# Finer scheduling of the per-group layer epilogues: turn position of the close message groups, steps of update, gcn3 and last, and the lead of the own-block subtraction

A Trainium2 kernel in raw Bass, reviewed for correctness before it was run.

## The reference

~~~python
import numpy as np
import jax
import jax.numpy as jnp
def _softmax(x, axis=-1):
    return jax.nn.softmax(x, axis=axis)
def _gelu(x):
    return jax.nn.gelu(x, approximate=True)
def _silu(x):
    return jax.nn.silu(x)
def _sigmoid(x):
    return jax.nn.sigmoid(x)
def _layernorm(x, axis=-1, eps=1e-05):
    m = jnp.mean(x, axis=axis, keepdims=True)
    v = jnp.var(x, axis=axis, keepdims=True)
    return (x - m) / jnp.sqrt(v + eps)
def _scatter_add(tgt, idx, src, axis=0):
    return tgt.at[idx].add(src)
def _segment_sum(src, seg, n):
    return jax.ops.segment_sum(src, seg, n)
kernel_name = 'mk_gnn_preln_d4_gnn_r8_20fe96'
def setup_inputs(seed: int=0):
    np.random.seed(seed)
    _w = jnp.asarray
    def _rec_inputs():
        import jax
        import jax.numpy as jnp
        _gk = jax.random.key(seed)
        x = -0.000202 + 1 * jax.random.normal(jax.random.fold_in(_gk, 1), (6250, 128), jnp.float32)
        _s = jax.random.randint(jax.random.fold_in(_gk, 2), (50000,), 0, 6250, jnp.int32)
        _d = jax.random.randint(jax.random.fold_in(_gk, 3), (50000,), 0, 6250, jnp.int32)
        _loop = jnp.arange(6250, dtype=jnp.int32)
        src = jnp.concatenate([_s, _d, _loop])
        dst = jnp.concatenate([_d, _s, _loop])
        _o = jnp.argsort(dst, stable=True)
        src = src[_o]
        dst = dst[_o]
        return (x, src, dst)
    x, src, dst = _rec_inputs()
    def _L0_gnn_setup():
        import jax, jax.numpy as jnp
        import numpy as np
        N_NODES = 6250
        N_EDGES = 100000
        IN_CH = 128
        OUT_CH = 128
        MLP_HID = 64
        key = jax.random.key(seed)
        ks = jax.random.split(key, 8)
        x = jax.random.normal(ks[0], (N_NODES, IN_CH), dtype=jnp.float32)
        edge_index = jax.random.randint(ks[1], (2, N_EDGES), 0, N_NODES, dtype=jnp.int64)
        s1 = 1.0 / np.sqrt(2 * IN_CH)
        mlp_w1 = jax.random.uniform(ks[2], (2 * IN_CH, MLP_HID), jnp.float32, -s1, s1)
        mlp_b1 = jax.random.uniform(ks[3], (MLP_HID,), jnp.float32, -s1, s1)
        s2 = 1.0 / np.sqrt(MLP_HID)
        mlp_w2 = jax.random.uniform(ks[4], (MLP_HID, 1), jnp.float32, -s2, s2)
        mlp_b2 = jax.random.uniform(ks[5], (1,), jnp.float32, -s2, s2)
        s3 = 1.0 / np.sqrt(IN_CH)
        conv_w = jax.random.uniform(ks[6], (IN_CH, OUT_CH), jnp.float32, -s3, s3)
        conv_b = jnp.zeros((OUT_CH,), jnp.float32)
        return {'x': x, 'edge_index': edge_index, 'mlp_w1': mlp_w1, 'mlp_b1': mlp_b1, 'mlp_w2': mlp_w2, 'mlp_b2': mlp_b2, 'conv_w': conv_w, 'conv_b': conv_b}
    _L0_gnn_all = _L0_gnn_setup()
    _L0_gnn_in = {k: v for k, v in _L0_gnn_all.items() if k in ('mlp_w1', 'mlp_b1', 'mlp_w2', 'mlp_b2', 'conv_w', 'conv_b')}
    del _L0_gnn_all
    def _L1_gnn_setup():
        import jax, jax.numpy as jnp
        import numpy as np
        N_NODES = 6250
        N_EDGES = 100000
        IN_CH = 128
        HID_CH = 256
        OUT_CH = 128
        def _gcn_norm(edge_index, num_nodes):
            loop = jnp.arange(num_nodes, dtype=edge_index.dtype)
            src = jnp.concatenate([edge_index[0], loop])
            dst = jnp.concatenate([edge_index[1], loop])
            deg = jax.ops.segment_sum(jnp.ones_like(dst, dtype=jnp.float32), dst, num_segments=num_nodes)
            dis = jnp.where(deg > 0, jax.lax.rsqrt(deg), 0.0)
            norm = dis[src] * dis[dst]
            return (src, dst, norm)
        def _gcn_conv(x, W, b, src, dst, norm, num_nodes):
            h = x @ W
            msg = h[src] * norm[:, None]
            out = jax.ops.segment_sum(msg, dst, num_segments=num_nodes)
            return out + b
        key = jax.random.key(seed)
        ks = jax.random.split(key, 8)
        x = jax.random.normal(ks[0], (N_NODES, IN_CH), dtype=jnp.float32)
        edge_index = jax.random.randint(ks[1], (2, N_EDGES), 0, N_NODES, dtype=jnp.int64)
        batch = jnp.zeros((N_NODES,), dtype=jnp.int64)
        W1 = jax.random.normal(ks[2], (IN_CH, HID_CH), dtype=jnp.float32) / np.sqrt(IN_CH)
        b1 = jnp.zeros((HID_CH,), dtype=jnp.float32)
        W2 = jax.random.normal(ks[3], (HID_CH, OUT_CH), dtype=jnp.float32) / np.sqrt(HID_CH)
        b2 = jnp.zeros((OUT_CH,), dtype=jnp.float32)
        return {'x': x, 'edge_index': edge_index, 'batch': batch, 'W1': W1, 'b1': b1, 'W2': W2, 'b2': b2}
    _L1_gnn_all = _L1_gnn_setup()
    _L1_gnn_in = {k: v for k, v in _L1_gnn_all.items() if k in ('W1', 'b1', 'W2', 'b2')}
    del _L1_gnn_all
    def _L2_gnn_setup():
        import jax, jax.numpy as jnp
        import numpy as np
        N_NODES = 12500
        N_EDGES = 75000
        D = 128
        H = 256
        key = jax.random.key(seed)
        ks = jax.random.split(key, 8)
        nodes = jax.random.normal(ks[0], (N_NODES, D), dtype=jnp.float32)
        senders = jax.random.randint(ks[1], (N_EDGES,), 0, N_NODES)
        receivers = jax.random.randint(ks[2], (N_EDGES,), 0, N_NODES)
        s = 0.05
        return {'nodes': nodes, 'senders': senders, 'receivers': receivers, 'Wm1': jax.random.normal(ks[3], (D, H), dtype=jnp.float32) * s, 'bm1': jnp.zeros((H,), dtype=jnp.float32), 'Wm2': jax.random.normal(ks[4], (H, D), dtype=jnp.float32) * s, 'bm2': jnp.zeros((D,), dtype=jnp.float32), 'Wn1': jax.random.normal(ks[5], (2 * D, H), dtype=jnp.float32) * s, 'bn1': jnp.zeros((H,), dtype=jnp.float32), 'Wn2': jax.random.normal(ks[6], (H, D), dtype=jnp.float32) * s, 'bn2': jnp.zeros((D,), dtype=jnp.float32)}
    _L2_gnn_all = _L2_gnn_setup()
    _L2_gnn_in = {k: v for k, v in _L2_gnn_all.items() if k in ('Wm1', 'bm1', 'Wm2', 'bm2', 'Wn1', 'bn1', 'Wn2', 'bn2')}
    del _L2_gnn_all
    def _L3_gnn_setup():
        import jax, jax.numpy as jnp
        import numpy as np
        N_NODES = 12500
        N_EDGES = 200000
        D_IN = 128
        D_HID = 128
        D_OUT = 128
        def _gcn_norm(edge_index, n_nodes):
            loop = jnp.arange(n_nodes, dtype=edge_index.dtype)
            src = jnp.concatenate([edge_index[0], loop])
            dst = jnp.concatenate([edge_index[1], loop])
            deg = jax.ops.segment_sum(jnp.ones_like(dst, dtype=jnp.float32), dst, num_segments=n_nodes)
            dinv = jnp.where(deg > 0, jax.lax.rsqrt(deg), 0.0)
            norm = dinv[src] * dinv[dst]
            return (src, dst, norm)
        def _gcn_conv(x, W, b, src, dst, norm, n_nodes):
            h = x @ W
            msg = h[src] * norm[:, None]
            out = jax.ops.segment_sum(msg, dst, num_segments=n_nodes)
            return out + b
        key = jax.random.key(seed)
        ks = jax.random.split(key, 8)
        x = jax.random.normal(ks[0], (N_NODES, D_IN), dtype=jnp.float32)
        edge_index = jax.random.randint(ks[1], (2, N_EDGES), 0, N_NODES, dtype=jnp.int64)
        def glorot(k, fan_in, fan_out):
            s = jnp.sqrt(6.0 / (fan_in + fan_out)).astype(jnp.float32)
            return jax.random.uniform(k, (fan_in, fan_out), jnp.float32, -s, s)
        return {'x': x, 'edge_index': edge_index, 'W0': glorot(ks[2], D_IN, D_HID), 'b0': jnp.zeros((D_HID,), jnp.float32), 'W1': glorot(ks[3], D_HID, D_HID), 'b1': jnp.zeros((D_HID,), jnp.float32), 'W2': glorot(ks[4], D_HID, D_OUT), 'b2': jnp.zeros((D_OUT,), jnp.float32)}
    _L3_gnn_all = _L3_gnn_setup()
    _L3_gnn_in = {k: v for k, v in _L3_gnn_all.items() if k in ('W0', 'b0', 'W1', 'b1', 'W2', 'b2')}
    del _L3_gnn_all
    return {'x': x, 'src': src, 'dst': dst, 'L0_gnn_mlp_w1': _L0_gnn_in['mlp_w1'], 'L0_gnn_mlp_b1': _L0_gnn_in['mlp_b1'], 'L0_gnn_mlp_w2': _L0_gnn_in['mlp_w2'], 'L0_gnn_mlp_b2': _L0_gnn_in['mlp_b2'], 'L0_gnn_conv_w': _L0_gnn_in['conv_w'], 'L0_gnn_conv_b': _L0_gnn_in['conv_b'], 'L1_gnn_W1': _L1_gnn_in['W1'], 'L1_gnn_b1': _L1_gnn_in['b1'], 'L1_gnn_W2': _L1_gnn_in['W2'], 'L1_gnn_b2': _L1_gnn_in['b2'], 'L2_gnn_Wm1': _L2_gnn_in['Wm1'], 'L2_gnn_bm1': _L2_gnn_in['bm1'], 'L2_gnn_Wm2': _L2_gnn_in['Wm2'], 'L2_gnn_bm2': _L2_gnn_in['bm2'], 'L2_gnn_Wn1': _L2_gnn_in['Wn1'], 'L2_gnn_bn1': _L2_gnn_in['bn1'], 'L2_gnn_Wn2': _L2_gnn_in['Wn2'], 'L2_gnn_bn2': _L2_gnn_in['bn2'], 'L3_gnn_W0': _L3_gnn_in['W0'], 'L3_gnn_b0': _L3_gnn_in['b0'], 'L3_gnn_W1': _L3_gnn_in['W1'], 'L3_gnn_b1': _L3_gnn_in['b1'], 'L3_gnn_W2': _L3_gnn_in['W2'], 'L3_gnn_b2': _L3_gnn_in['b2']}
def reference(x, src, dst, L0_gnn_mlp_w1, L0_gnn_mlp_b1, L0_gnn_mlp_w2, L0_gnn_mlp_b2, L0_gnn_conv_w, L0_gnn_conv_b, L1_gnn_W1, L1_gnn_b1, L1_gnn_W2, L1_gnn_b2, L2_gnn_Wm1, L2_gnn_bm1, L2_gnn_Wm2, L2_gnn_bm2, L2_gnn_Wn1, L2_gnn_bn1, L2_gnn_Wn2, L2_gnn_bn2, L3_gnn_W0, L3_gnn_b0, L3_gnn_W1, L3_gnn_b1, L3_gnn_W2, L3_gnn_b2):
    import jax
    import jax.numpy as jnp
    def _L0_gnn_ref(x, edge_index, mlp_w1, mlp_b1, mlp_w2, mlp_b2, conv_w, conv_b):
        import jax, jax.numpy as jnp
        import numpy as np
        N_NODES = 6250
        N_EDGES = 100000
        IN_CH = 128
        OUT_CH = 128
        MLP_HID = 64
        n = x.shape[0]
        row, col = (edge_index[0], edge_index[1])
        edge_feat = jnp.concatenate([x[row], x[col]], axis=-1)
        h = jax.nn.gelu(edge_feat @ mlp_w1 + mlp_b1, approximate=False)
        edge_weight = jax.nn.sigmoid(h @ mlp_w2 + mlp_b2)[:, 0]
        loop = jnp.arange(n, dtype=row.dtype)
        row_f = jnp.concatenate([row, loop])
        col_f = jnp.concatenate([col, loop])
        ew_f = jnp.concatenate([edge_weight, jnp.ones((n,), x.dtype)])
        deg = jax.ops.segment_sum(ew_f, col_f, num_segments=n)
        dinv = jnp.where(deg > 0, jax.lax.rsqrt(deg), 0.0)
        norm = dinv[row_f] * ew_f * dinv[col_f]
        xt = x @ conv_w
        msg = xt[row_f] * norm[:, None]
        out = jax.ops.segment_sum(msg, col_f, num_segments=n)
        return out + conv_b
    def _L1_gnn_ref(x, edge_index, batch, W1, b1, W2, b2):
        import jax, jax.numpy as jnp
        import numpy as np
        N_NODES = 6250
        N_EDGES = 100000
        IN_CH = 128
        HID_CH = 256
        OUT_CH = 128
        def _gcn_norm(edge_index, num_nodes):
            loop = jnp.arange(num_nodes, dtype=edge_index.dtype)
            src = jnp.concatenate([edge_index[0], loop])
            dst = jnp.concatenate([edge_index[1], loop])
            deg = jax.ops.segment_sum(jnp.ones_like(dst, dtype=jnp.float32), dst, num_segments=num_nodes)
            dis = jnp.where(deg > 0, jax.lax.rsqrt(deg), 0.0)
            norm = dis[src] * dis[dst]
            return (src, dst, norm)
        def _gcn_conv(x, W, b, src, dst, norm, num_nodes):
            h = x @ W
            msg = h[src] * norm[:, None]
            out = jax.ops.segment_sum(msg, dst, num_segments=num_nodes)
            return out + b
        n = x.shape[0]
        src, dst, norm = _gcn_norm(edge_index, n)
        h = jax.nn.relu(_gcn_conv(x, W1, b1, src, dst, norm, n))
        h = jax.nn.relu(_gcn_conv(h, W2, b2, src, dst, norm, n))
        return h
    def _L2_gnn_ref(nodes, senders, receivers, Wm1, bm1, Wm2, bm2, Wn1, bn1, Wn2, bn2):
        import jax, jax.numpy as jnp
        import numpy as np
        N_NODES = 12500
        N_EDGES = 75000
        D = 128
        H = 256
        m = jax.nn.relu(nodes @ Wm1 + bm1) @ Wm2 + bm2
        agg = jax.ops.segment_sum(m[senders], receivers, num_segments=nodes.shape[0])
        h = jnp.concatenate([nodes, agg], axis=-1)
        upd = jax.nn.relu(h @ Wn1 + bn1) @ Wn2 + bn2
        return nodes + upd
    def _L3_gnn_ref(x, edge_index, W0, b0, W1, b1, W2, b2):
        import jax, jax.numpy as jnp
        import numpy as np
        N_NODES = 12500
        N_EDGES = 200000
        D_IN = 128
        D_HID = 128
        D_OUT = 128
        def _gcn_norm(edge_index, n_nodes):
            loop = jnp.arange(n_nodes, dtype=edge_index.dtype)
            src = jnp.concatenate([edge_index[0], loop])
            dst = jnp.concatenate([edge_index[1], loop])
            deg = jax.ops.segment_sum(jnp.ones_like(dst, dtype=jnp.float32), dst, num_segments=n_nodes)
            dinv = jnp.where(deg > 0, jax.lax.rsqrt(deg), 0.0)
            norm = dinv[src] * dinv[dst]
            return (src, dst, norm)
        def _gcn_conv(x, W, b, src, dst, norm, n_nodes):
            h = x @ W
            msg = h[src] * norm[:, None]
            out = jax.ops.segment_sum(msg, dst, num_segments=n_nodes)
            return out + b
        n = x.shape[0]
        src, dst, norm = _gcn_norm(edge_index, n)
        h = jax.nn.relu(_gcn_conv(x, W0, b0, src, dst, norm, n))
        h = jax.nn.relu(_gcn_conv(h, W1, b1, src, dst, norm, n))
        return _gcn_conv(h, W2, b2, src, dst, norm, n)
    edge_index = jnp.stack([src, dst])
    batch0 = jnp.zeros((6250,), jnp.int32)
    h = jnp.maximum(_layernorm(x, axis=-1), 0.0)
    x = x + _L0_gnn_ref(h, edge_index, L0_gnn_mlp_w1, L0_gnn_mlp_b1, L0_gnn_mlp_w2, L0_gnn_mlp_b2, L0_gnn_conv_w, L0_gnn_conv_b)
    h = jnp.maximum(_layernorm(x, axis=-1), 0.0)
    x = x + _L1_gnn_ref(h, edge_index, batch0, L1_gnn_W1, L1_gnn_b1, L1_gnn_W2, L1_gnn_b2)
    h = jnp.maximum(_layernorm(x, axis=-1), 0.0)
    x = x + _L2_gnn_ref(h, src, dst, L2_gnn_Wm1, L2_gnn_bm1, L2_gnn_Wm2, L2_gnn_bm2, L2_gnn_Wn1, L2_gnn_bn1, L2_gnn_Wn2, L2_gnn_bn2)
    h = jnp.maximum(_layernorm(x, axis=-1), 0.0)
    x = x + _L3_gnn_ref(h, edge_index, L3_gnn_W0, L3_gnn_b0, L3_gnn_W1, L3_gnn_b1, L3_gnn_W2, L3_gnn_b2)
    return x
_drawn_inputs = setup_inputs
def setup_inputs(seed=0):
    import zlib
    import numpy as np
    out = dict(_drawn_inputs(seed))
    spreads = {'L0_gnn_conv_b': (0.0, 0.1),
     'L1_gnn_b1': (0.0, 0.1),
     'L1_gnn_b2': (0.0, 0.1),
     'L2_gnn_bm1': (0.0, 0.1),
     'L2_gnn_bm2': (0.0, 0.1),
     'L2_gnn_bn1': (0.0, 0.34),
     'L2_gnn_bn2': (0.0, 0.1),
     'L3_gnn_b0': (0.0, 0.477),
     'L3_gnn_b1': (0.0, 0.295),
     'L3_gnn_b2': (0.0, 0.1)}
    factors = {'L0_gnn_mlp_w1': 8.0, 'L0_gnn_mlp_b1': 8.0, 'L0_gnn_mlp_w2': 8.0}
    for name, (base, spread) in spreads.items():
        noise = np.random.default_rng([zlib.crc32(name.encode()), seed]).standard_normal(out[name].shape)
        drawn = base * np.exp(spread * noise) if base else spread * noise
        out[name] = jnp.asarray(drawn.astype(out[name].dtype))
    for name, factor in factors.items():
        out[name] = (out[name] * factor).astype(out[name].dtype)
    return out
~~~

## The kernel before

This version passed the check below.

Parts that the change does not touch are left out, as marked.

~~~python
import concourse.bass as bass
from concourse import mybir
from contextlib import ExitStack
P = 128
N = 6250
E = 106250
D = 128
MH = 64
HID = 256
EPS = 1e-5
WIN_SHIFT = 7
NW = -(-N // P)
NB = NW
T = -(-E // P)
TC = -(-T // P)
TPAD = TC * P
STEPS = T + NW - 1
S = 4
RING = 8
HELD = 8
SUMS = 4
LOW = 3
KEPT = 4
KEY_BATCH = 4
KEY_RING = 3
NORMS = 4
GROUPS = -(-STEPS // S)
KPAD = TPAD
READ_FROM = 68
FAR = 1 << 20
PARTS = 3
MB = 4
MC = -(-NW // MB)
STAT = ((0, 24), (24, NW))
X_PIECES = ((0, 12), (12, 24), (24, 36), (36, N // P))
assert KPAD >= GROUPS * S and 1 << WIN_SHIFT == P
DB = -(-N // P)
SETS = ((0, 24), (24, 32), (32, 40), (40, 44), (44, 47), (47, 49))
EARLIER = len(SETS) - 1
SPARE = DB
BLOCKS = DB + len(SETS)
ROW_BITS, SRC_BITS = 13, 6
RUN = 1024
RUN_TILES = RUN // P
RUNS = -(-E // RUN)
SLOTS = RUNS - 1
RA = RUNS // S
COLS = RUNS * RUN_TILES
SCATTERS = COLS // S
DUMP = (1 << SRC_BITS) - 1
SUB = 7
HALVES = 2
LAYERS = 6
ZERO_C = 25
WIDE = 4
GROUP = [(w, min(w + WIDE, w1)) for w0, w1 in SETS for w in range(w0, w1, WIDE)]
GS = len(GROUP)
GROUP_OF = [next(g for g, (w0, w1) in enumerate(GROUP) if w0 <= w < w1) for w in range(DB)]
LAST_C = {q: 32 if q == 2 else GROUP[-2][0] for q in range(1, LAYERS)}
PIECE_C = 5
PIECE_SIZE = PIECE_C * WIDE * P
AR = 4
SUB_SIZE = 3 * WIDE * P
SUB_RING = 3
LEAD = SUB_RING - 1
XR = 2
EARLY = [[(0, 24, 0, 24)], [(24, 32, 0, 24), (0, 32, 24, 32)], [(32, 40, 0, 32), (0, 40, 32, 40)],
         [(40, 44, 0, 40), (0, 44, 40, 44)], [(44, 47, 0, 44)], []]
LATE_C = [max((c1 for one in EARLY for b0, b1, c0, c1 in one if b0 <= w0 < b1), default=0) for w0, w1 in GROUP]
ORDER = [list(range(GS)) for q in range(LAYERS)]
# ... lines 71 to 73 left out
UNITS = []
# ... lines 75 to 80 left out
FIRST = {q: UNITS.index((q, SPARE, 0, DB, "spare")) for q in range(LAYERS)}
LAST_SET = UNITS.index((0, SPARE + EARLIER, 0, DB, "spare"))
DONE = [u for u, unit in enumerate(UNITS) if unit[4] in ("whole", "late")]
NUMBER = {u: k for k, u in enumerate(DONE)}
assert [UNITS[u][:2] for u in DONE] == [(q, g) for q in range(LAYERS) for g in ORDER[q]]
SUMMED = [sum(unit[4] != "spare" for unit in UNITS[:u + 1]) for u in range(len(UNITS))]
def cut(c0, c1, most):
    parts = -(-(c1 - c0) // most)
    ends = [c0 + (c1 - c0) * n // parts for n in range(parts + 1)]
    return list(zip(ends, ends[1:]))
PIECES, SUBS = [], []
def load(u, c0, c1):
# ... lines 93 to 96 left out
    for p0, p1 in cut(c0, c1, 2 * SUB if spare else PIECE_C):
        PIECES.append((u, p0, p1))
        ends = [p0, p0 + SUB, p1] if spare else [p0, p0 + (p1 - p0 + 1) // 2, p1] if p1 - p0 > 3 else [p0, p1]
        SUBS.extend((u, a, b, len(PIECES) - 1) for a, b in zip(ends, ends[1:]) if a < b)
for u, (q, w, c0, c1, kind) in enumerate(UNITS):
    if q == 0 or kind in ("early", "late") or (kind == "whole" and u != FIRST[q] + 1):
        load(u, c0, c1)
    elif kind == "spare":
        load(u, c0, LAST_C[q])
        load(u + 1, c0, LAST_C[q])
        load(u, LAST_C[q], c1)
        load(u + 1, LAST_C[q], c1)
START, END = {}, {}
for t, (u, c0, c1, n) in enumerate(SUBS):
    START.setdefault(u, t)
    END[u] = t
PIECE_LAST = {n: t for t, (u, c0, c1, n) in enumerate(SUBS) if n is not None}
BY_DVE = [u >= LAST_SET and UNITS[u][4] in ("whole", "spare") and (c0 // SUB in (1, 3, 5) if UNITS[u][4] == "spare" else c1 - c0 == 2)
          for u, c0, c1, n in SUBS]
CAST_ACT = [sum(not d for d in BY_DVE[:t + 1]) for t in range(len(SUBS))]
CAST_DVE = [sum(BY_DVE[:t + 1]) for t in range(len(SUBS))]
def width(u):
    return 1 if UNITS[u][4] == "spare" else GROUP[UNITS[u][1]][1] - GROUP[UNITS[u][1]][0]
def at_work(u, columns):
    t = END[u] + 1
    while t < len(SUBS) and columns > 0:
        columns -= (SUBS[t][2] - SUBS[t][1]) * HALVES * max(width(SUBS[t][0]), 2) * P
        t += 1
    return t - 1
TURN, AUX, UP, DOWN, TAKE = {}, {}, {}, {}, {}
BEHIND_END = {"gcn1": (4000, 13000), "message": (28000, 36000), "update": (4000, 18000), "gcn3": (None, 4000), "last": (None, 4000)}
KINDS = ["gcn1", "message", "update", "gcn3", "gcn3", "last"]
for k, u in enumerate(DONE):
    q, g = UNITS[u][:2]
    up, down = BEHIND_END[KINDS[q]]
    behind = DONE[k + 1:k + 4] + [None] * 3
    close = q == 1 and all(b is not None and UNITS[b][0] == 1 for b in behind[:3])
    ends = [END[b] if b is not None else len(SUBS) for b in behind[:3]]
    if close:
        turn, aux, up, down = ends[0], ends[1], ends[1], ends[2]
    else:
        turn = min(at_work(u, 4000), ends[0])
        next_turn = min(at_work(behind[0], 4000), ends[1]) if behind[0] is not None and UNITS[behind[0]][0] == 1 else len(SUBS)
        aux = min(at_work(u, 24000), ends[1], next_turn) if KINDS[q] == "message" else max(END[u] - 1, START[u])
        down = min(at_work(u, down), ends[2])
        up = min(at_work(u, up), ends[1]) if up else None
    if KINDS[q] == "message":
        TURN.setdefault(turn, []).append(k)
    if q < 2:
        AUX.setdefault(aux, []).append(k)
    if q < 3:
        UP.setdefault(up, []).append(k)
    DOWN.setdefault(down, []).append(k)
    steps = {"gcn1": 2, "message": 2, "update": 5, "gcn3": 2, "last": 1}[KINDS[q]]
    for n in range(steps):
        TAKE.setdefault(min(down + (0 if close else n), len(SUBS)), []).append((k, n))
for at in (TURN, AUX, UP, DOWN, TAKE):
    order = sum((at[t] for t in sorted(at)), [])
    assert order == sorted(order)
OWN = {n: len([m for m in range(n) if UNITS[PIECES[m][0]][0] == 2 and UNITS[PIECES[m][0]][4] == "whole"
                and PIECES[m][1] < GROUP[UNITS[PIECES[m][0]][1]][1] and PIECES[m][2] > GROUP[UNITS[PIECES[m][0]][1]][0]])
       for n, (u, p0, p1) in enumerate(PIECES)
       if UNITS[u][0] == 2 and UNITS[u][4] == "whole" and p0 < GROUP[UNITS[u][1]][1] and p1 > GROUP[UNITS[u][1]][0]}
PIECE_FIRST = {n: min(t for t in range(len(SUBS)) if SUBS[t][3] == n) for n in OWN}
X_USES = [k for k in range(len(DONE)) if UNITS[DONE[k]][0] in (1, 2, 5)]
BATCH_SHIFT = 5
BATCH = S * RUN_TILES
CROSS = 6
BEHIND = 16
NOT_FIRST = 2 * RUN
assert 1 << BATCH_SHIFT == S * RUN_TILES and RUNS % S == 0 and SLOTS <= P and DB <= DUMP and GROUPS * S <= KPAD and COLS <= KPAD
def after(eng, sem, value):
    if value > 0:
        eng.wait_ge(sem, value)
def pipeline(count, stages):
    for at in range(count + max(lag for lag, _ in stages)):
        for lag, stage in stages:
            if 0 <= at - lag < count:
                stage(at - lag)
def build(nc, a, out):
    f32, i32, bf16, f16, f32r = mybir.dt.float32, mybir.dt.int32, mybir.dt.bfloat16, mybir.dt.float16, mybir.dt.float32r
    ALU, ACT, AX = mybir.AluOpType, mybir.ActivationFunctionType, mybir.AxisListType
    ENG = mybir.EngineType
    table = nc.dram_tensor("table", (NW * P, MH + D), f32, kind="Internal").ap()
    h_rows = nc.dram_tensor("h_rows", (GROUPS, P, S * D), f32, kind="Internal").ap()
    onehot_list = nc.dram_tensor("onehot_list", (GROUPS, P, S * P), bf16, kind="Internal").ap()
    low_list = nc.dram_tensor("low_list", (KPAD, P), bf16, kind="Internal").ap()
    edge_list = [nc.dram_tensor(n, (TPAD, P), i32, kind="Internal").ap() for n in ("src_list", "dst_list")]
    adj = nc.dram_tensor("adj", (BLOCKS * P << ROW_BITS, 1), f16, kind="Internal").ap()
    x_list = nc.dram_tensor("x_list", (NB * P, D), f32, kind="Internal").ap()
    adj_rows = adj.rearrange("(w p r) o -> w p (r o)", p=P, r=1 << ROW_BITS)
    with ExitStack() as ctx, ExitStack() as early:
        def sb(name, shape, dt=f32, at=ctx):
            return at.enter_context(nc.sbuf_tensor(name, shape, dt))
        def sem(name):
            return ctx.enter_context(nc.semaphore(name))
# ... lines 193 to 196 left out
        count16 = scattering[:, KPAD:].bitcast(f16)
        x_rows = scattering[:, 0:XR * WIDE * D].rearrange("p (r b d) -> p r b d", r=XR, b=WIDE)
        carry_of = sb("carry_of", [P, DB])
        dinv = sb("dinv", [P, 2, NB])
# ... lines 201 to 203 left out
        rstd = sb("rstd", [P, MB])
        group_iota = sb("group_iota", [P, WIDE * P], f16)
        spare_sum = sb("spare_sum", [P, DB, P], f16)
        room = spare_sum[:, :, :].rearrange("p c j -> p (c j)").bitcast(f32)
# ... lines 208 to 227 left out
        assert at + P <= DB * P // 2
        slots = sb("slots", [P, WIDE * P], f32r)
        w_conv = {n: sb("w_" + n, [P, D]) for n in ("L3_gnn_W0", "L3_gnn_W1", "L3_gnn_W2")}
        w_up = {n: sb("w_" + n, [P, HID]) for n in ("L1_gnn_W1", "L2_gnn_Wm1")}
# ... lines 232 to 318 left out
        spare_parts = sb("spare_parts", [P, HALVES, D], f32r)
        source_t = sb("source_t", [P, WIDE * P])
        other_t = sb("other_t", [P, WIDE * P])
        hidden = sb("hidden", [P, 2, WIDE * P])
        source = sb("source", [P, WIDE, D])
        work = sb("work", [P, WIDE, D])
        stats_d = sb("stats_d", [P, WIDE, nc.vector.BN_STATS_DIM])
        moments_d = sb("moments_d", [P, WIDE, nc.vector.BN_AGGR_DIM])
        rstd_d = sb("rstd_d", [P, WIDE])
        shift_d = sb("shift_d", [P, WIDE])
        rows_i = lists[:, :, :, :]
        spot = acc.ap().rearrange("p b d -> p (b d)")
        REACHED = TC * KPAD // 2
# ... lines 332 to 340 left out
        ps = ctx.enter_context(nc.psum_tensor("ps", [P, 4096], f32))
        BANK = 512
# ... lines 343 to 366 left out
        MESSAGE = dict(kind="message", up=w_up["L2_gnn_Wm1"], up_b=b_col["L2_gnn_bm1"], down=w_down["L2_gnn_Wm2"])
        UPDATE = dict(kind="update", up=w_up2, up_b=b_col["L2_gnn_bn1"], down=w_down["L2_gnn_Wn2"])
# ... lines 369 to 371 left out
        LAYER = [GCN1, MESSAGE, UPDATE, GCN3A, GCN3B, GCN3C]
# ... lines 373 to 483 left out
        NODE_LOADS = 5
        LOADS = len(w_conv) + len(w_up) + len(w_down) + 1 + len(b_row) + 2 * len(b_col)
        STEPS_READ = 6
        ROOTS_AT = 3
        CLEARING = 20
# ... lines 489 to 491 left out
        ZEROINGS = sum(len(zeroings(w, half)) for w in range(BLOCKS) for half in range(2)) + DB + 1
# ... lines 493 to 504 left out
        SPARE_PIECES = {}
# ... lines 506 to 510 left out
        def cast(eng, t):
# ... lines 512 to 515 left out
            if n is not None:
                p0, p1 = PIECES[n][1:]
                eng.wait_ge(piece_in[n % AR], 16 * (n // AR + 1))
                if n in OWN:
                    eng.wait_ge(own_off, OWN[n] + 1)
                of = pieces[:, n % AR, 0:b * (p1 - p0) * P].rearrange("p (b c j) -> p b c j", b=b, j=P)[:, :, c0 - p0:c1 - p0, :]
                if b == 1:
# ... lines 523 to 525 left out
            return to.rearrange("p b c j -> p (b c j)"), spare_sum[:, c0:c1, :].rearrange("p c j -> p (c j)")
        def place_of(k):
            q, g = UNITS[DONE[k]][:2]
            return (q, g) + GROUP[g] + (KINDS[q],)
# ... lines 530 to 636 left out
        def _(pool):
# ... lines 638 to 644 left out
            pool.wait_ge(iotas, 4)
            nc.gpsimd.iota(group_iota[:, :], [[1, WIDE * P]], base=0, channel_multiplier=0,
                           allow_small_or_imprecise_dtypes=True)
            nc.gpsimd.affine_select(out=ident[:, :], in_=ones[:, :], compare_op=ALU.is_equal, fill=0.0, base=0,
# ... lines 649 to 705 left out
            def load_x(n):
                q, g, w0, w1, kind = place_of(X_USES[n])
                after(pool, x_kept[n % XR], kept_before(n))
                pool.dma_start(x_rows[:, n % XR, 0:w1 - w0, :], x_list[w0 * P:w1 * P, :].rearrange("(b p) d -> p b d", p=P)
                               ).then_inc(x_back[n % XR], 16)
            def store_x(n):
                q, g, w0, w1, kind = place_of(X_USES[n])
                if q == 1:
                    x_now = x_rows[:, n % XR, 0:w1 - w0, :]
                    pool.wait_ge(sourced, n + 1)
                    nc.gpsimd.tensor_tensor(x_now, x_now, source[:, 0:w1 - w0, :], ALU.add).then_inc(h_added, 1)
                    pool.wait_ge(h_added, 2 * n + 1)
                    nc.gpsimd.tensor_tensor(x_now, x_now, b_row["L2_gnn_bn2"][:, :].unsqueeze(1).to_broadcast([P, w1 - w0, D]), ALU.add
                                            ).then_inc(h_added, 1)
                    pool.wait_ge(h_added, 2 * n + 2)
                elif q == 2:
                    pool.wait_ge(sourced, n + 1)
                else:
                    pool.wait_ge(x_new, n - 2 * GS + 1)
# ... lines 725 to 736 left out
        def _(act):
# ... lines 738 to 807 left out
            def scale_sums(i):
                b0, b1 = node_blocks(i)
                act.wait_ge(conv_fed, i + 1)
                for b in range(b0, b1):
                    last = nc.scalar.activation(node_pre[:, i % 2, b - b0, :], node_pre[:, i % 2, b - b0, :], ACT.Copy, scale=dinv[:, 0, b:b + 1])
                last.then_inc(conv_scaled, 1)
            def copy_sums(i):
                b0, b1 = node_blocks(i)
                act.wait_ge(conv_turned, i + 1)
                after(act, conv_multiplied, i - 1)
                nc.scalar.copy(node_t[:, i % 2, 0:(b1 - b0) * P], ps_node_t[:, i % 2, 0:(b1 - b0) * P]).then_inc(conv_turned_sb, 1)
            def take_roots(i):
                act.wait_ge(conv_variances, i + 1)
                nc.scalar.activation(rstd[:, :], rstd[:, :], ACT.Sqrt).then_inc(conv_roots, 1)
            def keep_norms(i):
                b0, b1 = node_blocks(i)
                act.wait_ge(conv_normed, i + 1)
                nc.scalar.activation(tab[0][:, b0:b1, 0, :], conv_norm[:, i % 2, 0:b1 - b0, :], ACT.Relu).then_inc(conv_first, 1)
            pipeline(MC, [(0, scale_sums), (3, keep_norms), (0, copy_sums), (2, take_roots)])
            roots = [0]
            def take_root():
                roots[0] += 1
                act.wait_ge(d_var, roots[0])
                nc.scalar.activation(rstd_d[:, :], rstd_d[:, :], ACT.Sqrt).then_inc(d_root, 1)
            def normalize(k):
                q, g, w0, w1, kind = place_of(k)
                n = X_USES.index(k)
                act.wait_ge(scales_set, n + 1)
                if kind == "message":
                    act.wait_ge(aux_set, k)
                    after(act, h_added, 2 * n)
                else:
                    act.wait_ge(tabled, k)
                to = source if kind == "message" else work
                for b in range(w1 - w0):
                    last = nc.scalar.activation(to[:, b, :], x_rows[:, n % XR, b, :], ACT.Relu, bias=shift_d[:, b:b + 1], scale=rstd_d[:, b:b + 1])
                last.then_inc(sourced, 1)
            def copy_aux(k):
                q, g, w0, w1, kind = place_of(k)
                of = ps_aux[:, 0:w1 - w0, :].rearrange("p b d -> p (b d)")
                act.wait_ge(aux_set, k + 1)
                if kind == "message":
                    nc.scalar.copy(acc_t(w0, w1), of).then_inc(other_set, 1)
                else:
                    after(act, reduced, SUMMED[DONE[k - 1]] if k > 0 else 0)
                    nc.scalar.copy(other_t[:, 0:(w1 - w0) * P], of).then_inc(other_set, 1)
            def relu_hidden(k):
                q, g, w0, w1, kind = place_of(k)
                act.wait_ge(upped, k + 1)
                after(act, downed, k)
                for half in range(2):
                    last = nc.scalar.activation(hidden[:, half, 0:(w1 - w0) * P], ps_up[:, half, 0:(w1 - w0) * P], ACT.Relu,
                                                bias=LAYER[q]["up_b"][:, half:half + 1])
                last.then_inc(hidden_set, 1)
            def widen(t):
                if t < len(SUBS) and not BY_DVE[t]:
                    to, of = cast(act, t)
                    nc.scalar.copy(to, of).then_inc(cast_act, 1)
            for t in range(LEAD):
                widen(t)
            for t in range(len(SUBS) + 1):
                widen(t + LEAD)
                for k in TURN.get(t - 2, ()):
                    normalize(k)
                for k in AUX.get(t - 1, ()):
                    copy_aux(k)
                for k in UP.get(t - 1, ()):
                    relu_hidden(k)
                for k in TURN.get(t - 1, ()):
                    take_root()
                for k, step in TAKE.get(t - 1, ()):
                    if step == 2:
                        take_root()
                    elif step == 3:
                        normalize(k)
        @block.tensor
        def _(pe):
            pe.wait_ge(iotas, 18)
            pe.wait_ge(reached_set, 1)
            for k0 in range(0, KPAD, KPAD // 2):
                for c in range(TC):
                    nc.tensor.matmul(ps_tile_halves[:, k0 // (KPAD // 2), :], ones_b, reached[:, c, k0:k0 + KPAD // 2],
                                     start=(c == 0), stop=(c == TC - 1))
            for k in range(TC):
                for c in range(TC):
                    last = nc.tensor.matmul(ps_tile_t[:, k:k + 1], reached[:, c, k * P:(k + 1) * P], ones_b[:, 0:1],
                                            start=(c == 0), stop=(c == TC - 1))
            last.then_inc(tiles_counted, 1)
            pe.wait_ge(in_sets_set, 1)
            nc.tensor.matmul(ps_needed, ones[:, :], in_sets_p[:, :], start=True, stop=True).then_inc(needed_counted, 1)
            def turn_nodes(i):
                b0, b1 = node_blocks(i)
                pe.wait_ge(h_set, i + 1)
                after(pe, node_turned_sb, i - 1)
                for b in range(b1 - b0):
                    last = nc.tensor.transpose(ps_node_t[:, i % 2, b * P:(b + 1) * P], h[:, b0 + b, :], ident[:, :])
                last.then_inc(node_turned, 1)
            def multiply_nodes(i):
                b0, b1 = node_blocks(i)
# ... lines 907 to 927 left out
            pe.wait_ge(nat_set, 1)
            ends = dst_nat[:, RUN_TILES - 1:RUN_TILES - 1 + RUN_TILES * SLOTS:RUN_TILES]
            for k in range(2):
                first, last = k * (KPAD // 2), (k + 1) * (KPAD // 2)
# ... lines 932 to 935 left out
                nc.tensor.matmul(ps_changes[:, k, off:], corner, dst_nat[:, first + off - 1:last - 1], start=False, stop=True)
            nc.tensor.matmul(ps_carry_b, ident[:, P - 1:P].to_broadcast([P, P]), ends, start=True, stop=True)
            nc.tensor.matmul(ps_carry_p[0:SLOTS, :], ends, ident[:, P - 1:P], start=True, stop=True).then_inc(nat_changes, 1)
            pe.wait_ge(changed_set, 1)
            pe.wait_ge(zero_set, 2)
# ... lines 941 to 952 left out
            def spread_keys(g):
                while batches[0] * KEY_BATCH < min(COLS, COLS * (g + 2) // GROUPS):
                    b = batches[0]
                    batches[0] += 1
# ... lines 957 to 1031 left out
            def add_sources(t):
# ... lines 1033 to 1039 left out
                if u == 0:
                    pe.wait_ge(conv_written, (c1 - 1) // MB + 1)
                elif q > 0:
                    due = max(tables_for(q, c) for c in range(c0, c1))
                    if due > seen[0]:
# ... lines 1045 to 1062 left out
            def add_spare(u):
                q, g, w0, w1, kind = place_of(NUMBER[u])
                to = ps_sum[SUMMED[u] % 2]
                pe.wait_ge(spare_set, spares(u))
# ... lines 1067 to 1071 left out
            def turn_sum(k):
                q, g, w0, w1, kind = place_of(k)
                pe.wait_ge(reduced, SUMMED[DONE[k]])
                after(pe, turn_taken, k - GS)
# ... lines 1076 to 1078 left out
            def set_aux(k):
                q, g, w0, w1, kind = place_of(k)
                after(pe, other_set, k)
                if kind == "message":
                    pe.wait_ge(sourced, k - GS + 1)
                for w in range(w0, w1):
                    of = source[:, w - w0, :] if kind == "message" else dinv[:, 1, w:w + 1].to_broadcast([P, P])
                    last = nc.tensor.transpose(ps_aux[:, w - w0, :], of, ident[:, :])
                last.then_inc(aux_set, 1)
            def up(k):
                q, g, w0, w1, kind = place_of(k)
                one = LAYER[q]
# ... lines 1091 to 1106 left out
                last.then_inc(upped, 1)
            def down(k):
                q, g, w0, w1, kind = place_of(k)
                one = LAYER[q]
# ... lines 1111 to 1141 left out
        def _(dve):
# ... lines 1143 to 1195 left out
            link(nc.vector.tensor_scalar(needed[:, :], needed[:, :], float(16 * RUN_TILES), float(16 * RUN_TILES), ALU.mult, ALU.add))
            nc.vector.tensor_scalar(needed[:, :], needed[:, :], 16 * SCATTERS, None, ALU.min).then_inc(needed_set, 1)
            invert_roots(1)
            def take_src(i):
# ... lines 1200 to 1217 left out
            def take_steps(i):
                if i == STEPS_READ:
                    dve.wait_ge(edges_turned, 1)
                    link(nc.vector.tensor_copy(src_of[:, :], ps_edges[:, 0, :]))
                    nc.vector.scalar_tensor_tensor(local_dst[:, :], window_f[:, :], -float(P), ps_edges[:, 1, :],
                                                   ALU.mult, ALU.add).then_inc(steps_set, 1)
            dve.wait_ge(node_weights_in, 16 * NODE_LOADS)
            pipeline(MC, [(0, take_src), (0, read_steps), (0, split_nodes), (3, take_steps)])
# ... lines 1226 to 1268 left out
            by_half = key[:, :].rearrange("p (h k) -> p h k", h=2)
            nc.vector.scalar_tensor_tensor(by_half, ps_runs, float(1 << ROW_BITS), by_half, ALU.mult, ALU.add).then_inc(keys_set, 1)
            due = [0]
            def compare():
# ... lines 1273 to 1288 left out
            def dedupe(b):
# ... lines 1290 to 1292 left out
                nc.vector.scalar_tensor_tensor(dumped[:, :], of, float(NOT_FIRST), dump_f[:, :], ALU.is_ge, ALU.mult)
                nc.vector.tensor_scalar(count16[:, b * BATCH:(b + 1) * BATCH], of, float(NOT_FIRST), None, ALU.min).then_inc(deduping, 1)
                dve.wait_ge(deduping, b * 2 + 1)
                nc.vector.tensor_tensor(at, at, keep[:, :], ALU.bitwise_and).then_inc(deduping, 1)
# ... lines 1297 to 1311 left out
            def reduce_logits(g):
                dve.wait_ge(e_gelu, g + 1)
                nc.vector.tensor_tensor(scaled[:, g % 2], gelu[:, g % 2], w_mlp2[:, :].unsqueeze(1).to_broadcast([P, S, MH]),
                                        ALU.mult).then_inc(e_scaled, 1)
                dve.wait_ge(e_scaled, g + 1)
                after(dve, e_tanh, g - 1)
                nc.vector.tensor_reduce(logit[:, g % 2], scaled[:, g % 2], AX.X, ALU.add).then_inc(e_logit, 1)
            def write_weights(g):
                dve.wait_ge(e_tanh, g + 1)
                now, left, split = new_weight[:, g % 2], rest[:, g % 2], weight_parts[:, g % 2]
                nc.vector.tensor_scalar(now, tanh_half[:, g % 2], 0.5, 0.5, ALU.mult, ALU.add).then_inc(splitting, 1)
                compare_for(g + 4, 1)
                dve.wait_ge(splitting, g * 4 + 1)
# ... lines 1325 to 1348 left out
            dve.wait_ge(inverses, PARTS + 1)
            nc.vector.tensor_tensor(dinv[:, :, :], dinv[:, :, :], deg_ok[:, :, :], ALU.mult).then_inc(inverses, 1)
            dve.wait_ge(inverses, PARTS + 2)
            link(nc.vector.tensor_copy(inv_parts[:, 0, :], dinv[:, 0, 0:DB]))
# ... lines 1353 to 1355 left out
            nc.vector.tensor_scalar(carry_of[0:SLOTS, :], chunk_iota[0:SLOTS, 0, :], -float(P), carry_p[0:SLOTS, 0:1], ALU.mult, ALU.add)
            link(nc.vector.tensor_tensor(h[:, 0:NW, :], h[:, 0:NW, :], dinv[:, 0, 0:NW].unsqueeze(2).to_broadcast([P, NW, D]), ALU.mult))
            def turn_low(g):
                dve.wait_ge(low_in[g % LOW], 16 * (g // LOW + 1))
# ... lines 1360 to 1362 left out
            def pick(g):
                j = g % 2
                dve.wait_ge(spread, g + 1)
                for s in range(S):
                    k = g * S + s
                    last = nc.vector.scalar_tensor_tensor(inv_all[:, s, :], chunk_iota[:, 0, :], chunk_of[:, k:k + 1],
                                                          ps_inv[:, j, s, :], ALU.is_equal, ALU.mult,
                                                          accum_out=inv_src[:, j, s:s + 1])
                last.then_inc(picking, 1)
                dve.wait_ge(picking, g + 1)
                after(dve, onehots, GROUPS + g - NORMS + 1 if g >= NORMS else 0)
                nc.vector.tensor_tensor(norm[:, g % NORMS, :], inv_src[:, j, :], weight[:, g * S:(g + 1) * S], ALU.mult).then_inc(picked, 1)
            def add_products(g, window):
                dve.wait_ge(summed, GROUPS + g + 1)
# ... lines 1377 to 1406 left out
            def norm_result(i):
                b0, b1 = node_blocks(i)
                dve.wait_ge(conv_roots, i + 1)
                link(nc.vector.reciprocal(rstd[:, :], rstd[:, :]))
                link(nc.vector.tensor_tensor(rstd[:, 0:b1 - b0], rstd[:, 0:b1 - b0], dinv[:, 1, b0:b1], ALU.mult))
                for b in range(b0, b1):
                    last = nc.vector.tensor_scalar(conv_norm[:, i % 2, b - b0, :], x[:, b, :], moments[:, b - b0, 0:1], rstd[:, b - b0:b - b0 + 1],
                                                   ALU.subtract, ALU.mult)
                last.then_inc(conv_normed, 1)
                dve.wait_ge(conv_normed, i + 1)
# ... lines 1417 to 1428 left out
            def measure(k, at, many):
                after(dve, sourced, X_USES.index(k))
                for b in range(many):
                    last = nc.vector.bn_stats(stats_d[:, b, :], at[:, b, :])
# ... lines 1433 to 1437 left out
            def set_scales(k):
                q, g, w0, w1, kind = place_of(k)
                many = w1 - w0
                roots[0] += 1
                dve.wait_ge(d_root, roots[0])
                link(nc.vector.reciprocal(rstd_d[:, 0:many], rstd_d[:, 0:many]))
                if kind == "update":
                    link(nc.vector.tensor_tensor(rstd_d[:, 0:many], rstd_d[:, 0:many], dinv[:, 1, w0:w1], ALU.mult))
                nc.vector.scalar_tensor_tensor(shift_d[:, 0:many], moments_d[:, 0:many, 0], -1.0, rstd_d[:, 0:many], ALU.mult, ALU.mult
                                               ).then_inc(scales_set, 1)
            def take_own_off(n):
                u, p0, p1 = PIECES[n]
                w0, w1 = GROUP[UNITS[u][1]]
                dve.wait_ge(piece_in[n % AR], 16 * (n // AR + 1))
                for c in range(max(p0, w0), min(p1, w1)):
                    at = ((c - w0) * (p1 - p0) + c - p0) * P
                    last = nc.vector.tensor_tensor(pieces[:, n % AR, at:at + P], pieces[:, n % AR, at:at + P], own[:, :], ALU.subtract)
                last.then_inc(own_off, 1)
            def x_at(k):
                n = X_USES.index(k)
                dve.wait_ge(x_back[n % XR], 16 * (n // XR + 1))
                return x_rows[:, n % XR, 0:place_of(k)[3] - place_of(k)[2], :]
            def split(table, hi, lo, signal):
                link(nc.vector.tensor_copy(hi, table))
                nc.vector.tensor_tensor(lo, table, hi, ALU.subtract).then_inc(signal, 1)
            def take_spare(u):
                dve.wait_ge(used, END[u] + 1)
                summed_f = source[:, 0, :]
                if UNITS[u][0] == 2:
# ... lines 1467 to 1482 left out
            def take_early(u):
                q, g, c0, c1, kind = UNITS[u]
                w0, w1 = GROUP[g]
                at, of = acc_t(w0, w1), ps_sum[SUMMED[u] % 2][:, 0:(w1 - w0) * P]
                dve.wait_ge(used, END[u] + 1)
                if c0 == 0:
                    nc.vector.tensor_copy(at, of).then_inc(reduced, 1)
# ... lines 1490 to 1492 left out
            def take_sums(k):
                q, g, w0, w1, kind = place_of(k)
                u = DONE[k]
                n = (w1 - w0) * P
                of, to = ps_sum[SUMMED[u] % 2][:, 0:n], source_t[:, 0:n]
                dve.wait_ge(merged, k + 1)
                wait_source_free(dve, k - 1)
                if kind == "gcn1":
                    dve.wait_ge(other_set, k + 1)
                    nc.vector.tensor_tensor(to, of, other_t[:, 0:n], ALU.mult).then_inc(reduced, 1)
                elif UNITS[u][4] == "late":
                    nc.vector.tensor_tensor(to, of, acc_t(w0, w1), ALU.add).then_inc(reduced, 1)
                else:
# ... lines 1506 to 1510 left out
            def take_turned(k):
                q, g, w0, w1, kind = place_of(k)
                many = w1 - w0
                at = work[:, 0:many, :]
                dve.wait_ge(turned, k - GS + 1)
                after(dve, tabled, tables[0])
                nc.vector.tensor_tensor(at, ps_turn[:, 0:many, :], inverses_of(w0, w1), ALU.mult).then_inc(turn_taken, 1)
                dve.wait_ge(turn_taken, k - GS + 1)
                link(nc.vector.tensor_tensor(at, at, rows_of("L1_gnn_b2", w0, w1), ALU.add))
# ... lines 1520 to 1524 left out
            def take_down(k, step):
                q, g, w0, w1, kind = place_of(k)
                many = w1 - w0
                at = work[:, 0:many, :]
                of = ps_down[:, 0:many, :]
                inv = inverses_of(w0, w1)
                to = tab[(q + 1) % 2]
                def taken(instruction):
                    instruction.then_inc(d_taken, 1)
                    dve.wait_ge(d_taken, k + 1)
                if step == 0:
                    dve.wait_ge(downed, k + 1)
                    if k > GS * (LAYERS - 1):
                        dve.wait_ge(x_new, k - GS * (LAYERS - 1))
                    elif k > 0:
                        dve.wait_ge(tabled, k)
                if kind == "gcn1" and step == 0:
                    taken(nc.vector.tensor_tensor(at, of, inv, ALU.mult))
                elif kind == "message" and step == 0:
                    taken(nc.vector.tensor_tensor(at, of, rows_of("L2_gnn_bm2", w0, w1), ALU.add))
                elif kind == "update" and step == 0:
                    x_now = x_at(k)
                    taken(nc.vector.tensor_tensor(x_now, x_now, of, ALU.add))
                elif kind == "update" and step == 1:
                    measure(k, x_at(k), many)
                elif kind == "update" and step == 2:
                    set_scales(k)
                elif kind == "update" and step == 3:
                    pass
                elif kind == "gcn3" and step == 0:
                    taken(nc.vector.tensor_tensor(at, of, inv, ALU.mult))
                    link(nc.vector.tensor_tensor(at, at, LAYER[q]["b"][:, :].unsqueeze(1).to_broadcast([P, many, D]), ALU.add))
                    link(nc.vector.scalar_tensor_tensor(at, at, 0.0, inv, ALU.max, ALU.mult))
                elif kind == "last":
                    x_now = x_at(k)
                    taken(nc.vector.tensor_tensor(at, of, inv, ALU.mult))
                    link(nc.vector.tensor_tensor(at, at, LAYER[q]["b"][:, :].unsqueeze(1).to_broadcast([P, many, D]), ALU.add))
                    nc.vector.tensor_tensor(x_now, x_now, at, ALU.add).then_inc(x_new, 1)
                else:
                    if k == 0:
                        dve.wait_ge(x_stored, 16 * MC)
                    if kind == "update":
                        dve.wait_ge(sourced, k - GS + 1)
                    split(at, to[:, w0:w1, 0, :], to[:, w0:w1, 1, :], tabled)
                    tables[0] += 1
            def make_slot(k):
                w0, w1 = place_of(k)[2:4]
                n = (w1 - w0) * P
                after(dve, merged, k)
                nc.vector.tensor_scalar(slots[0:SLOTS, 0:n], group_iota[0:SLOTS, 0:n], carry_of[0:SLOTS, w0:w0 + 1], None,
                                        ALU.is_equal).then_inc(slotted, 1)
            def take(u):
                if u in NUMBER:
                    take_sums(NUMBER[u])
                elif UNITS[u][4] == "spare":
                    take_spare(u)
                else:
                    take_early(u)
            combining = {PIECE_LAST[n]: n for n in SPARE_PIECES}
            clearing = {PIECE_FIRST[n] - LEAD - 1: n for n in OWN}
            for t in range(len(SUBS) + 1):
                ended = SUBS[t - 1][0] if t > 0 and END[SUBS[t - 1][0]] == t - 1 else None
                if t < len(SUBS) and START[SUBS[t][0]] == t and SUBS[t][0] in NUMBER:
                    make_slot(NUMBER[SUBS[t][0]])
                if ended is not None:
                    take(ended)
                for k in TURN.get(t - 1, ()):
                    take_turned(k)
                for k, step in TAKE.get(t - 1, ()):
                    take_down(k, step)
                if t in clearing:
                    take_own_off(clearing[t])
                if t + LEAD < len(SUBS) and BY_DVE[t + LEAD]:
                    to, of = cast(dve, t + LEAD)
                    nc.vector.tensor_copy(to, of).then_inc(cast_dve, 1)
                for at in range(t + LEAD if t else 0, t + LEAD + 1):
                    if at in combining:
                        combine(combining[at])
            for k in TURN.get(len(SUBS), ()):
                take_turned(k)
            for k, step in TAKE.get(len(SUBS), ()):
                take_down(k, step)
def kernel(**inputs):
    import numpy as np
# ... lines 1609 to 1612 left out
    aps = {name: nc.dram_tensor(f"in_{name}", v.shape, mybir.dt.from_np(v.dtype), kind="ExternalInput").ap()
           for name, v in arrays.items()}
    out = nc.dram_tensor("out", (N, D), mybir.dt.float32, kind="ExternalOutput").ap()
# ... lines 1616 to 1619 left out
~~~

## The change

The change spreads the per-group epilogue over more positions of the sub stream, so that VectorE and ScalarE are held up for shorter stretches between casts. Message groups that follow each other closely are turned one sub after their sums end. The update normalization is issued in two halves. The gcn3 and last epilogues free `ps_down` in a step of their own before the bias work, and the own-block subtraction runs one sub earlier.

~~~diff
--- before.py
+++ after.py
@@ -132,9 +132,9 @@
     behind = DONE[k + 1:k + 4] + [None] * 3
     close = q == 1 and all(b is not None and UNITS[b][0] == 1 for b in behind[:3])
     ends = [END[b] if b is not None else len(SUBS) for b in behind[:3]]
     if close:
-        turn, aux, up, down = ends[0], ends[1], ends[1], ends[2]
+        turn, aux, up, down = min(END[u] + 1, ends[0]), ends[1], ends[1], ends[2]
     else:
         turn = min(at_work(u, 4000), ends[0])
         next_turn = min(at_work(behind[0], 4000), ends[1]) if behind[0] is not None and UNITS[behind[0]][0] == 1 else len(SUBS)
         aux = min(at_work(u, 24000), ends[1], next_turn) if KINDS[q] == "message" else max(END[u] - 1, START[u])
@@ -146,9 +146,9 @@
         AUX.setdefault(aux, []).append(k)
     if q < 3:
         UP.setdefault(up, []).append(k)
     DOWN.setdefault(down, []).append(k)
-    steps = {"gcn1": 2, "message": 2, "update": 5, "gcn3": 2, "last": 1}[KINDS[q]]
+    steps = {"gcn1": 2, "message": 2, "update": 6, "gcn3": 3, "last": 2}[KINDS[q]]
     for n in range(steps):
         TAKE.setdefault(min(down + (0 if close else n), len(SUBS)), []).append((k, n))
 for at in (TURN, AUX, UP, DOWN, TAKE):
     order = sum((at[t] for t in sorted(at)), [])
@@ -828,9 +828,9 @@
             def take_root():
                 roots[0] += 1
                 act.wait_ge(d_var, roots[0])
                 nc.scalar.activation(rstd_d[:, :], rstd_d[:, :], ACT.Sqrt).then_inc(d_root, 1)
-            def normalize(k):
+            def normalize(k, b0, b1):
                 q, g, w0, w1, kind = place_of(k)
                 n = X_USES.index(k)
                 act.wait_ge(scales_set, n + 1)
                 if kind == "message":
@@ -838,11 +838,12 @@
                     after(act, h_added, 2 * n)
                 else:
                     act.wait_ge(tabled, k)
                 to = source if kind == "message" else work
-                for b in range(w1 - w0):
+                for b in range(b0, min(b1, w1 - w0)):
                     last = nc.scalar.activation(to[:, b, :], x_rows[:, n % XR, b, :], ACT.Relu, bias=shift_d[:, b:b + 1], scale=rstd_d[:, b:b + 1])
-                last.then_inc(sourced, 1)
+                if b1 >= w1 - w0:
+                    last.then_inc(sourced, 1)
             def copy_aux(k):
                 q, g, w0, w1, kind = place_of(k)
                 of = ps_aux[:, 0:w1 - w0, :].rearrange("p b d -> p (b d)")
                 act.wait_ge(aux_set, k + 1)
@@ -867,9 +868,9 @@
                 widen(t)
             for t in range(len(SUBS) + 1):
                 widen(t + LEAD)
                 for k in TURN.get(t - 2, ()):
-                    normalize(k)
+                    normalize(k, 0, WIDE)
                 for k in AUX.get(t - 1, ()):
                     copy_aux(k)
                 for k in UP.get(t - 1, ()):
                     relu_hidden(k)
@@ -878,9 +879,11 @@
                 for k, step in TAKE.get(t - 1, ()):
                     if step == 2:
                         take_root()
                     elif step == 3:
-                        normalize(k)
+                        normalize(k, 0, WIDE // 2)
+                    elif step == 4 and place_of(k)[3] - place_of(k)[2] > WIDE // 2:
+                        normalize(k, WIDE // 2, WIDE)
         @block.tensor
         def _(pe):
             pe.wait_ge(iotas, 18)
             pe.wait_ge(reached_set, 1)
@@ -1548,17 +1551,19 @@
                 elif kind == "update" and step == 1:
                     measure(k, x_at(k), many)
                 elif kind == "update" and step == 2:
                     set_scales(k)
-                elif kind == "update" and step == 3:
+                elif kind == "update" and step in (3, 4):
                     pass
                 elif kind == "gcn3" and step == 0:
                     taken(nc.vector.tensor_tensor(at, of, inv, ALU.mult))
+                elif kind == "gcn3" and step == 1:
                     link(nc.vector.tensor_tensor(at, at, LAYER[q]["b"][:, :].unsqueeze(1).to_broadcast([P, many, D]), ALU.add))
                     link(nc.vector.scalar_tensor_tensor(at, at, 0.0, inv, ALU.max, ALU.mult))
+                elif kind == "last" and step == 0:
+                    taken(nc.vector.tensor_tensor(at, of, inv, ALU.mult))
                 elif kind == "last":
                     x_now = x_at(k)
-                    taken(nc.vector.tensor_tensor(at, of, inv, ALU.mult))
                     link(nc.vector.tensor_tensor(at, at, LAYER[q]["b"][:, :].unsqueeze(1).to_broadcast([P, many, D]), ALU.add))
                     nc.vector.tensor_tensor(x_now, x_now, at, ALU.add).then_inc(x_new, 1)
                 else:
                     if k == 0:
@@ -1580,9 +1585,9 @@
                     take_spare(u)
                 else:
                     take_early(u)
             combining = {PIECE_LAST[n]: n for n in SPARE_PIECES}
-            clearing = {PIECE_FIRST[n] - LEAD - 1: n for n in OWN}
+            clearing = {PIECE_FIRST[n] - LEAD - 2: n for n in OWN}
             for t in range(len(SUBS) + 1):
                 ended = SUBS[t - 1][0] if t > 0 and END[SUBS[t - 1][0]] == t - 1 else None
                 if t < len(SUBS) and START[SUBS[t][0]] == t and SUBS[t][0] in NUMBER:
                     make_slot(NUMBER[SUBS[t][0]])
~~~

## The check

The check is the build for the chip, then a run in the instruction-level simulator with its race detector on. The run must end, and the outputs must be finite and agree with the reference within bounds. The ways it can end:

A. it passes
B. a data race: two accesses to the same memory (SBUF, PSUM or DRAM) that nothing orders, a PSUM bank conflict among them
C. a semaphore race: a wait that different increments can meet, or an increment or clear that is not ordered with a wait and can change what the wait sees
D. deadlock or hang: instructions wait on each other for ever, whether the build finds the cycle, the simulator stops, or the run times out
E. NaN or inf turns up in an output or on the way
F. wrong values: finite, but they differ from the reference by more than the check allows
G. a read of memory that was never written or still holds another tile's data, or an access out of bounds
H. the build refuses the kernel: no space, an operand or instruction that the hardware rules do not allow, or a check of the builder such as low-precision accumulation
I. the chip stops the program with an error

## The review, before the run

**Step numbers shared by two engines (least trusted).** `TAKE` holds `(k, n)` pairs that both the VectorE and the ScalarE programs walk. VectorE's `take_down` tests kind and step together. ScalarE's loop tests only the step: `if step == 2: take_root()`, then `elif step == 3` and `elif step == 4`. That was sound while `update` was the only kind with a step 2, since gcn1, message and gcn3 had 2 steps and last had 1.

The new table is `"update": 6, "gcn3": 3, "last": 2`, so gcn3 now emits `(k, 2)`. On VectorE that pair falls through to the final `else` and does the `split`, as meant. On ScalarE it calls `take_root()`, which does `roots[0] += 1` and `act.wait_ge(d_var, roots[0])`.

Counts: `SETS` with `WIDE = 4` gives 6+2+2+1+1+1, so GS = 13 groups. The shown wait protocol implies one `d_var` signal per `measure`. A measure is due once per message group, matched by the `TURN` root, and once per update group at step 1. That makes 26 increments.

The legitimate roots are 13 from `TURN` and 13 from update step 2, also 26. The assertion that `TAKE` is sorted puts every update step before any gcn3 step. The first gcn3 group is k = 39, and its step 2 makes ScalarE wait for `d_var >= 27`. Neither a gcn3 nor a last step calls `measure`, so nothing can supply the 27th increment.

ScalarE then stops widening subs. TensorE runs out of casts after the `LEAD` of 2, and VectorE then waits on `used` for sums that never end. The run cannot finish.

**Import-time order assertions.** Whole groups of layers 2 to 5 have about 20 subs (49 columns, 10 pieces, two subs each). An update `down` lies about 8 subs past END, or 10, 15 and 6 for the last three groups. The smallest gap between neighbours is about 11, and six steps need 5. For gcn3, `down` is about END+2 and three steps fit. `TURN` at END+1 stays increasing. These assertions hold.

**Earlier turn for close groups.** The late units have five columns (44 to 49), hence two subs. With e = END[k], `turn_sum(k)` is at e+1, `take_root` at ScalarE trip e+2, and `normalize(k)` at e+3. `normalize(k)` waits for `aux_set >= k`, which is `set_aux(k-1)` at TensorE position e+2. ScalarE has widened through e+5 by then, so TensorE can get there. `set_aux(k-1)` needs `normalize(k-1)` at e+1, which is earlier. There is no cycle, and `source` stays guarded by `aux_set` and `h_added`.

**`source_t`, `work`, `ps_turn`.** `take_sums(k+1)` still calls `wait_source_free` for k. `turn_sum` waits for `turn_taken`. `take_turned` waits for all of `tabled`. These are safe in the lines shown.

**Split normalize.** Widths are 4, 3 and 2. Width 2 signals `sourced` at step 3, because `b1 >= w1 - w0`, and skips step 4. Widths 3 and 4 signal only at step 4. That is one increment per group, and VectorE's step 5 waits for `sourced` at `k - GS + 1`. This is correct.

**last in two steps.** Step 0 moves `ps_down` to `work`, guarded by `x_new`, and step 1 adds the bias and updates `x_now`. The final group's step 1 lands at `len(SUBS)`, which VectorE's tail loop handles. This is safe.

**Clearing one trip earlier.** `PIECE_FIRST[n] - LEAD - 2` keys stay distinct. Piece n-4 ends at least four subs before piece n starts, and VectorE has already issued its own casts of it. `piece_in` and `own_off` are still waited for, and nothing cycles here.

**Numerics, shapes, memory.** No arithmetic, dtype or allocation changes. Splitting the activation by block gives the same values.

Chances: A 2%, B 1%, C 1%, D 93%, E 0%, F 1%, G 1%, H 1%, I 0%.

Forecast: D.

## The result

The version deadlocked.

~~~text
DeadlockException: Deadlock detected!
simulate(): machine quiescent with 41 timeline(s) still parked — deadlock:
  core 0 I-11678: parked on SemWait { wait: SyncWait { sync_type: semaphore, id: 233, ant_name: Some("x_new"), wait_mode: sem_ge_imm, wait_value: Some(1), wait_reg: None }, receive_overhead_ns: 8 }
  core 0 I-18181: parked on SemWait { wait: SyncWait { sync_type: semaphore, id: 251, ant_name: Some("d_var"), wait_mode: sem_ge_imm, wait_value: Some(27), wait_reg: None }, receive_overhead_ns: 8 }
  core 0 I-18183: parked on DeviceAcquire { device: Engine { engine: Activation, component: WAIT_STAGE }, role: OTHER, parts: DeviceParts { mask: 65535, mode: 0 } }
  core 0 I-3719: parked on SemWait { wait: SyncWait { sync_type: semaphore, id: 225, ant_name: Some("cast_act"), wait_mode: sem_ge_imm, wait_value: Some(703), wait_reg: None }, receive_overhead_ns: 0 }
  core 0 I-64124: parked on DeviceAcquire { device: Engine { engine: PE, component: WAIT_STAGE }, role: OTHER, parts: DeviceParts { mask: 65535, mode: 0 } }
  core 0 I-64124: parked on SemWait { wait: SyncWait { sync_type: semaphore, id: 225, ant_name: Some("cast_act"), wait_mode: sem_ge_imm, wait_value: Some(703), wait_reg: None }, receive_overhead_ns: 29 }
  core 0 I-64125: parked on DeviceAcquire { device: Engine { engine: PE, component: WAIT_STAGE }, role: OTHER, parts: DeviceParts { mask: 65535, mode: 0 } }
  core 0 I-64126: parked on DeviceAcquire { device: Engine { engine: PE, component: WAIT_STAGE }, role: OTHER, parts: DeviceParts { mask: 65535, mode: 0 } }
  core 0 I-64127: parked on DeviceAcquire { device: Engine { engine: PE, component: WAIT_STAGE }, role: OTHER, parts: DeviceParts { mask: 65535, mode: 0 } }
  core 0 I-64128: parked on DeviceAcquire { device: Engine { engine: PE, component: WAIT_STAGE }, role: OTHER, parts: DeviceParts { mask: 65535, mode: 0 } }
  core 0 I-64129: parked on DeviceAcquire { device: Engine { engine: PE, component: WAIT_STAGE }, role: OTHER, parts: DeviceParts { mask: 65535, mode: 0 } }
  core 0 I-64131: parked on DeviceAcquire { device: Engine { engine: PE, component: WAIT_STAGE }, role: OTHER, parts: DeviceParts { mask: 65535, mode: 0 } }
  core 0 I-64132: parked on DeviceAcquire { device: Engine { engine: PE, component: WAIT_STAGE }, role: OTHER, parts: DeviceParts { mask: 65535, mode: 0 } }
  core 0 I-64138: parked on DeviceA
~~~

## The repair

A later version passed the same check. Against the failing version:

~~~diff
--- before.py
+++ after.py
@@ -871,18 +871,20 @@
                 for k in TURN.get(t - 2, ()):
                     normalize(k, 0, WIDE)
                 for k in AUX.get(t - 1, ()):
                     copy_aux(k)
                 for k in UP.get(t - 1, ()):
                     relu_hidden(k)
                 for k in TURN.get(t - 1, ()):
                     take_root()
                 for k, step in TAKE.get(t - 1, ()):
+                    if place_of(k)[-1] != "update":
+                        continue
                     if step == 2:
                         take_root()
                     elif step == 3:
                         normalize(k, 0, WIDE // 2)
                     elif step == 4 and place_of(k)[3] - place_of(k)[2] > WIDE // 2:
                         normalize(k, WIDE // 2, WIDE)
         @block.tensor
         def _(pe):
             pe.wait_ge(iotas, 18)
~~~

## Why

**The fault.** `TAKE` holds `(k, step)` pairs that two engine programs walk. VectorE's `take_down` looks at the kind as well as the step. ScalarE's loop tests the step alone:

`if step == 2: take_root()`

Before the change the step table was `"gcn1": 2, "message": 2, "update": 5, "gcn3": 2, "last": 1`. Only `update` had a step 2, so the missing kind test did no harm. The change made it `"update": 6, "gcn3": 3, "last": 2`. The gcn3 groups now emit `(k, 2)`. VectorE takes that as the final `else` with its `split`. ScalarE takes it as a request for a square root.

**The arithmetic.** `SETS` cut by `WIDE = 4` gives 6+2+2+1+1+1 = 13 groups, so `GS` is 13. ScalarE takes a root for each of the 13 message groups through `TURN`, and for each of the 13 update groups at step 2. That is 26.

`take_root` waits with `act.wait_ge(d_var, roots[0])`. The variance side is `measure`, which update reaches at step 1. Its increment and the message-side call stand in lines left out, but 26 signals match the 26 intended roots.

The asserted sort of `TAKE` puts all update steps before any gcn3 step. The first gcn3 group is k = 39, and its `(39, 2)` is the 27th root. No gcn3 or last step calls `measure`.

**Who waits for whom.** In ScalarE's program the 27th `take_root()` stands before the `widen(t + LEAD)` calls of all later trips. It waits for `d_var` at 27. That increment would have to come from VectorE's `measure`, but VectorE's program has no 27th one, so the wait has no holder.

TensorE's sub stream needs the casts that ScalarE would issue after the wait. It is parked on `cast_act` at 703. In VectorE's program the casts wait for `used`, and further on the last layer raises `x_new`. The parked wait for `x_new` at 1 has the value that `store_x` in the Pool program computes for its first last-layer use: `n - 2 * GS + 1` with n = 26. The tool's line `ant_name: Some("d_var")` with `wait_value: Some(27)` is the root; the other printed waits follow from it.

**The repair.** The two added lines are

`if place_of(k)[-1] != "update":`
`continue`

`place_of` ends with the kind, so ScalarE now acts only on update's pairs. The roots return to 26, and update's steps 2, 3 and 4 work as before. This is a cure: the unmatched waits, one per gcn3 group, are no longer emitted. The stray `Sqrt` over `rstd_d` and the extra `d_root` signal of each go with them.

The repair touches nothing else. The earlier `turn`, the two-part `normalize`, the split of gcn3 and last, and the earlier `clearing` all stay in the version that passed. None of them was therefore at fault by itself: the third gcn3 step did harm only through the reader without a kind test.

**Not settled.** The tool text is cut off, and none of its printed lines names VectorE. The engine of the second `cast_act` wait (I-3719) is not named. Which sub the value 703 belongs to cannot be counted from the lines shown.

## On a chip

Yes, it would hang a chip too: a semaphore wait whose value no instruction ever supplies cannot end there either, and the run would finish in an execution timeout. This rests on the code's counts and on the Trainium skill's page "Debugging Trainium Hangs", which lists unsatisfiable semaphore waits among the causes of kernel hangs; no chip run is shown.

## The review in hindsight

The review named the fault and the right letter. The deciding step was to read both consumers of `TAKE` after the step table changed, and to see that "ScalarE's loop tests only the step". The count then turned the suspicion into a forecast: 13 message roots plus 13 update roots are 26 signals, and k = 39 asks for `d_var >= 27`, the value in the tool's message.

It also predicted the spread of the stall: ScalarE stops widening, and TensorE runs out of casts. The parked `cast_act` wait bears that out. Its statement that VectorE then waits on `used` fits the code, but the printed part of the message does not show it.

The places it closed as safe (the earlier turn, the halved normalize, the two-step last, the earlier clearing) all remain in the version that passed.

## What to carry to other kernels

When a schedule table of (item, step) pairs is read by more than one engine's program, a change in the number of steps can change what each reader does. Go through each reader and ask whether a test on the step number alone still picks out only the kind it was written for. Then compare the highest value waited for on each semaphore with the total of its increments over the whole table: on a semaphore that is not cleared, a wait above that total parks its engine, and the engines that need its later work stall too.
